# A change to a kernel

A Trainium2 kernel in raw Bass. Each change is traced through the code before it is run; then its result is given, and at the end why.

## The inputs

From the reference program:

~~~python
kernel_name = 'mk_decoder_preln_d1_seqx_r8_20c5a9'
~~~

The reference program's inputs, by name, type and shape:

~~~text
x: float32 [8, 128, 128]
ctx_1024: float32 [8, 128, 128]
L0_attn_Wq: float32 [128, 128]
L0_attn_Wk: float32 [128, 128]
L0_attn_Wv: float32 [128, 128]
L0_attn_Wo: float32 [128, 128]
L0_attn_log_c: float32 []
L0_attn_log_beta: float32 []
L0_xattn_igate_kernel: float32 [384, 4]
L0_xattn_igate_bias: float32 [4]
L0_xattn_fgate_kernel: float32 [384, 4]
L0_xattn_fgate_bias: float32 [4]
L0_xattn_outnorm_scale: float32 [128]
L0_ffn_router_w: float32 [8, 128]
L0_ffn_gate_w: float32 [8, 128, 256]
L0_ffn_gate_b: float32 [8, 256]
L0_ffn_up_w: float32 [8, 128, 256]
L0_ffn_up_b: float32 [8, 256]
L0_ffn_down_w: float32 [8, 256, 128]
L0_ffn_down_b: float32 [8, 128]
~~~

## The kernel

This version passes the check below. Parts that the changes do not touch are left out, as marked.

~~~python
import numpy as np
import concourse.bass as bass
from concourse import mybir
from contextlib import ExitStack
B, S, D = 8, 128, 128
NT = B * S
H, DH = 16, 8
XH, XD = 4, 32
E, F, FC = 8, 256, 2
CB = 4
NCH = B // CB
CT = CB * S
PB = 2
NP = B // PB
PT_ = PB * S
# ... lines 16 to 19 left out
ACT_TAIL = {13: [("front", 0, 0)], 15: [("front", 0, 2)], 16: [("front", 0, 3)], 19: [("front", 0, 4), ("rows", 0)]}
DVE_TAIL = {13: [("front", 0, 0)], 14: [("front", 0, 1)], 18: [("front", 0, 3)], 19: [("rows", 0)]}
PE_TAIL = {14: [("front", 0, 1)], 15: [("front", 0, 2)], 19: [("front", 0, 4), ("rows", 0)]}
HALF = S // 2
NU = 2 * B
UW = 768
SLOTS = 8
# ... lines 27 to 37 left out
B_SEL = 128
# ... lines 39 to 43 left out
def constants():
    c = np.zeros((128, C_TOT), np.float32)
    p = np.arange(128)
    d = p // 4 % DH
    same = lambda f: f[:, None] == f[None, :]
    c[:, C_ID:C_ID + 128] = np.eye(128)
    c[:, C_BLK:C_BLK + 128] = same(p // 32) & same(p % 4)
    c[:, C_CM:C_CM + HALF] = np.where(np.arange(HALF)[None, :] > (p % HALF)[:, None], FAR, 0.0)
# ... lines 52 to 69 left out
    for part in range(3):
        b[8 * part:8 * part + 8, B_SEL:B_SEL + 8] = np.eye(8)
        for i in range(2):
            for j in range(2):
                at = B_SEL2 + i * S + j * HALF
                b[8 * part + 4 * i + 2 + j, at:at + HALF] = 1.0
# ... lines 76 to 79 left out
def head_rows():
    p = np.arange(128)
    return (8 * (p // 32 % 2) + 2 * (p % 4) + p // 64) * DH + p // 4 % DH
def stack_rows():
    r = np.zeros((128, 4, PT_), np.float32)
    row = np.arange(128)
    r[(row // DH % SLOTS == 6) & (row % DH >= 3) & (row % DH < 6)] = 1.0
    return r.astype(mybir.dt.np(mybir.dt.bfloat16))
def decoder_layer(nc, x, ctx, ctx_t, wq_t, wk_t, wv_t, wo_t, log_c, log_beta, ig_k, ig_b, fg_k, fg_b,
# ... lines 89 to 91 left out
    u8, u32 = mybir.dt.uint8, mybir.dt.uint32
    ALU, ACT, AX = mybir.AluOpType, mybir.ActivationFunctionType, mybir.AxisListType
    es = ExitStack()
    with es:
        def sb(name, shape, dt=fp32):
            return es.enter_context(nc.sbuf_tensor(name, shape, dt))
        def over(old, shape, dt=fp32, at=0):
            n = int(np.prod(shape[1:]))
            axes = " ".join("abcd"[:len(shape) - 1])
            flat = old[0:shape[0], at:at + n]
            flat = flat if dt == fp32 else flat.bitcast(dt)
# ... lines 103 to 109 stand in the diff
        cb = sb("cb", [128, B_TOT], bf16)
        ident = cf[:, C_ID:C_ID + 128]
        ident_b = cb[:, B_ID:B_ID + 128]
        headblk = cf[:, C_BLK:C_BLK + 128]
        col = lambda k, p=slice(0, 128): cf[p, C_COL + k:C_COL + k + 1]
        x_sb = sb("x_sb", [128, B, D])
        x1 = x_sb
# ... lines 117 to 141 left out
        qk_sq = over(proj_mem, [128, 2, CT], at=2 * CT)
        wn = over(proj_mem, [128, 2, CT], at=4 * CT)
        r1 = over(proj_mem, [128, 2, CT], at=6 * CT)
# ... lines 145 to 148 left out
        u1 = sb("u1", [128, 2, CT], bf16)
        split_mem = sb("split_mem", [128, NCH * SLOTS * CT])
        split = [split_mem[:, n * SLOTS * CT:(n + 1) * SLOTS * CT].bitcast(bf16)
                 .rearrange("p (s n t) -> p s n t", s=2, n=SLOTS) for n in range(NCH)]
        ctxT = over(split_mem, [128, NT], at=2048)
        ksl = sb("ksl", [128, CT], bf16)
        nsl = sb("nsl", [128, NCH, CT], bf16)
# ... lines 156 to 162 stand in the diff
        sqn = sb("sqn", [128, UW])
        wt = over(dist_mem, [128, 2, UW], at=4 * UW)
        da = over(dist_mem, [128, 2, UW], at=6 * UW)
        prod = over(dist_mem, [128, 2, UW], at=8 * UW)
        lp = sb("lp", [128, UW])
        m_ge = sb("m_ge", [128, 2, UW], u8)
        m_gt = sb("m_gt", [128, 2, UW], u8)
# ... lines 170 to 175 left out
        o_sb = sb("o_sb", [128, H, DH + 1])
        o_rec = sb("o_rec", [128, H])
        o_n = sb("o_n", [128, PB, H, DH])
        oT = sb("oT", [128, 128])
        xblk = [over(split_mem, [128, CB, XH, S]), over(dist_mem, [128, CB, XH, S], at=4 * NT)]
        frow = over(split_mem, [36, 2, CT], at=3072)
        lf = over(proj_mem, [4, CT], at=4 * CT)
        cs = over(proj_mem, [4, CT], at=5 * CT)
        runmax_all = [over(w1_mem, [128, CT], at=c * CT) for c in range(NCH)]
        runmax = [t[0:4, :] for t in runmax_all]
        arow = over(proj_mem, [36, CT], at=7 * CT)
        aT = sb("aT", [128, NCH, CB, 36])
        enm = sb("enm", [128, NCH, CB, XH])
        dT = over(split_mem, [128, 2, XH, S], at=4096)
        cT = over(split_mem, [128, 2, XH, S], at=5120)
        hs = over(dist_mem, [128, CB, XH, XD + 1], at=6 * NT)
        hden = sb("hden", [128, 3, CB * XH])
        hn = over(split_mem, [128, CB * XH, XD], at=6144)
        hc = over(split_mem, [128, CB * XH, XD], at=6656)
        hq = over(split_mem, [128, CB * XH, XD], at=7168)
        hst = over(dist_mem, [128, 8, CB * XH], at=6 * NT + 640)
        lg = sb("lg", [128, CB, E])
        top = sb("top", [128, CB, 8])
        topi = sb("topi", [128, CB, 8], u32)
# ... lines 200 to 205 left out
        xlo = sb("xlo", [128, NT], fp32r)
        whi = sb("whi", [128, 2, 2, F], fp32r)
        wlo = sb("wlo", [128, 2, 2, F], fp32r)
        sil = over(dist_mem, [128, 2, CT], at=3 * NT)
        hT = over(dist_mem, [128, 4, CT], at=4 * NT)
        P1 = es.enter_context(nc.psum_tensor("P1", [128, 2, 512], fp32))
        P2 = es.enter_context(nc.psum_tensor("P2", [128, 2, 512], fp32))
# ... lines 213 to 219 stand in the diff
                 "shift_done oT_done ge_done da_done sel_done prod_done dist_done nm_done o_copied o_done "
                 "x1_done gt_done causal_done nmT_full t_full pv_done oT_full wo_full g_full abs_done l1p_done "
                 "a_done rT_full aT_done enm_done ex_full dT_done cT_done hs_done hq_done hr_done lg_full "
# ... lines 223 to 233 stand in the diff
                self.i, self.k = i, k
            def __add__(self, d):
                return At(self.i, self.k + d)
            def __sub__(self, d):
                return At(self.i, self.k - d)
            def there(self):
                return self.i is not None or 0 <= self.k < NU
            def n(self, more=0):
                v = self.k + more
                if self.i is None:
                    return v if v > 0 else None
                assert v > 0, "a wait on a register stays above zero"
                return self.i * 4 + v
            def batch(self, more=0):
                v = 2 * (self.k // 4) + (self.k % 2) + more
                if self.i is None:
                    return v
                assert v > 0, "a wait on a register stays above zero"
                return self.i * 2 + v
            def ends_batch(self):
                return self.k % 4 >= 2 and self.there()
        def wait(eng, name, n):
            if n is None or (isinstance(n, int) and n <= 0):
                return
# ... lines 258 to 270 stand in the diff
        def linker(eng, name):
            count = [0]
            def link(ins):
                count[0] += 1
                ins.then_inc(sm[name], 1)
                eng.wait_ge(sm[name], count[0])
            return link
        NO = {(k, c): 2 * k + c for k in range(3) for c in range(NCH)}
        def chunk(t, c):
            return t[:, c * CB:(c + 1) * CB, :]
        def tok(t, c, b=None):
# ... lines 282 to 306 stand in the diff
            return (P1 if m < CB else P3)[:, m % 2, :]
        def cross_bank(m):
            return (PO, PM)[m % 2][:, :] if m < CB else P1[:, m % 2, :]
        def back_banks(c):
            return (PM[:, :], PO[:, :]) if c == 0 else (P3[:, 0, :], P3[:, 1, :])
        @block.sync
        def _(sp):
            xv = x.rearrange("b s d -> s b d")
            sp.dma_start(chunk(x_sb, 0), xv[:, 0:CB, :]).then_inc(x_in[0], 16)
            sp.dma_start(cf[:, :], const_f).then_inc(sm["cf_in"], 16)
            sp.dma_start(wq_sb[:, :], wq_t).then_inc(sm["wqkv_in"], 16)
            sp.dma_start(wk_sb[:, :], wk_t).then_inc(sm["wqkv_in"], 16)
            sp.dma_start(wv_sb[:, :], wv_t).then_inc(sm["wqkv_in"], 16)
            sp.dma_start(par[:, 0:1], log_c.to_broadcast([128, 1])).then_inc(sm["par_in"], 16)
            sp.dma_start(par[:, 1:2], log_beta.to_broadcast([128, 1])).then_inc(sm["par_in"], 16)
            sp.dma_start(cb[:, :], const_b).then_inc(sm["cb_in"], 16)
            sp.dma_start(chunk(x_sb, 1), xv[:, CB:B, :]).then_inc(x_in[1], 16)
            for k in range(2):
                sp.dma_start(sn_[k][:, :, :], stack_init).then_inc(sm["stack0"], 16)
            sp.dma_start(wo_sb[:, :], wo_t).then_inc(sm["misc_in"], 16)
            sp.dma_start(rw[:, :], router_t).then_inc(sm["misc_in"], 16)
            sp.dma_start(db[:, :], down_b).then_inc(sm["misc_in"], 16)
            sp.dma_start(gub[:, 0, :], gate_b).then_inc(sm["misc_in"], 16)
            sp.dma_start(gub[:, 1, :], up_b).then_inc(sm["misc_in"], 16)
            sp.dma_start(gb[0:4, :], ig_b).then_inc(sm["misc_in"], 16)
            sp.dma_start(gb[32:36, :], fg_b).then_inc(sm["misc_in"], 16)
            sp.dma_start(scale_row[:, :], norm_scale.to_broadcast([128, D])).then_inc(sm["misc_in"], 16)
            sp.wait_ge(sm["init_done"], 1)
            sp.dma_start(wg_raw[:, :, 0:4], ig_k.rearrange("(t p) h -> p t h", p=128)).then_inc(sm["misc_in"], 16)
            sp.dma_start(wg_raw[:, :, 32:36], fg_k.rearrange("(t p) h -> p t h", p=128)).then_inc(sm["misc_in"], 16)
            sp.wait_ge(sm["stack0"], 32)
            def store_q(n, done):
# ... lines 339 to 391 stand in the diff
                             chunk(acc, c)).then_inc(sm["out_done"], 16)
            sp.wait_ge(sm["out_done"], 16 * NCH)
        @block.gpsimd
        def _(pool):
            link = linker(pool, "chain_p")
            pool.memset(eps_col[:, :], LN_EPS)
            pool.memset(wg_raw[:, :, :], 0.0).then_inc(sm["init_done"], 1)
            link(pool.memset(vab[:, :, :, :], 0.0))
            for k in range(2):
                va = vab[:, :, k, 0:72].rearrange("p b (h n) -> p b h n", n=DH + 1)
                link(pool.memset(va[:, :, :, DH], 1.0))
                vb = vab[:, :, k, 72:144].rearrange("p b (i q n) -> p b i q n", i=4, q=2)
                link(pool.memset(vb[0:HALF, :, :, 0, DH], 1.0))
                link(pool.memset(vb[HALF:128, :, :, 1, DH], 1.0))
            pool.memset(shift[:, :], 0.0)
            pool.memset(ctx1[:, :, :, XD], 1.0).then_inc(sm["init_done"], 1)
            pool.wait_ge(sm["cb_in"], 16)
            for c in range(NCH):
                pool.tensor_copy(split[c][:, 0, 7, :], cb[:, B_SLOT:B_SLOT + 1].to_broadcast([128, CT]))
                pool.tensor_copy(split[c][:, 1, 6, :], cb[:, B_SLOT + 1:B_SLOT + 2].to_broadcast([128, CT]))
            for c in range(NCH):
                for s in range(2):
                    pool.wait_ge(sm["split_c"], 2 * c + s + 1)
                    first_mid, low = ((3, 5), (2, 0))[s]
# ... lines 416 to 423 stand in the diff
                        row = dist[:, g.k % 4, i * 384:(i + 1) * 384]
                        wideq = row[:, 0:256].rearrange("p (j n) -> p j n", j=2)[:, :, HALF:128]
                        near = row[:, 256:384].rearrange("p (j n) -> p j n", j=2)
                        cm = cf[:, C_CM:C_CM + HALF].unsqueeze(1).broadcast_to([128, 2, HALF])
# ... lines 428 to 434 stand in the diff
                    pass_waits(pool)
                    pool.tensor_scalar(m_gt[:, g.k % 2, :], e2[:, g.k % 2, :], 4.0 - ATT_EPS, None,
                                       ALU.is_gt).then_inc(sm["gt_done"], 1)
            def zeros(s):
# ... lines 439 to 460 stand in the diff
            pool.wait_ge(sm["exp_in"], 48)
            def prepare(z, e, slot):
                w = wgu[:, bass.ds(e, 1), :, :].rearrange("p a g f -> p (a g f)")
                hi = whi[:, slot].rearrange("p g f -> p (g f)")
                lo = wlo[:, slot].rearrange("p g f -> p (g f)")
                if not isinstance(z, int) or z >= 2:
                    pool.wait_ge(sm["gu_full"], z * 2 - 2)
                pool.tensor_copy(hi, w).then_inc(sm["whi_done"], 1)
                pool.wait_ge(sm["whi_done"], z + 1)
                pass_waits(pool)
                pool.tensor_tensor(lo, w, hi, ALU.subtract).then_inc(sm["w_ready"], 1)
            prepare(0, 0, 0)
            prepare(1, 1, 1)
            with pool.Fori(1, E // 2) as i:
                for j in range(2):
                    prepare(i * 2 + j, i * 2 + j, j)
            with pool.Fori(0, E // 2) as i:
# ... lines 478 to 480 left out
        def _(act):
# ... lines 482 to 484 left out
            def parameters():
                act.wait_ge(sm["cf_in"], 16)
                act.wait_ge(sm["par_in"], 32)
# ... lines 488 to 490 left out
            def rstd_start(n, var, eps, done, before, store):
                act.wait_ge(sm[before], n)
                link(A(store[0], var, ACT.Ln, bias=eps))
                A(store[1], store[0], ACT.Exp, scale=-0.5).then_inc(sm[done], 1)
# ... lines 495 to 498 left out
            def evacuate_xT(n, src, dst):
                act.wait_ge(sm["tr_full"], n + 1)
                A(dst, src, ACT.Copy).then_inc(sm["xT_done"], 1)
# ... lines 502 to 506 left out
            for c in range(NCH):
                wait(act, "split_b", 2 * c)
                wait(act, "nrm_full", 2 * c)
                for s in range(2):
                    act.wait_ge(sm["qk_full"], 2 * c + s + 1)
                    sign = 1.0 if s == 0 else -2.0
                    A(split[c][:, s, 0:3, :] if s == 0 else split[c][:, s, 1:6:2, :],
# ... lines 514 to 527 left out
                for k in range(2):
                    va = vab[:, c * CB:(c + 1) * CB, k, 0:72].rearrange("p b (h n) -> p b h n", n=DH + 1)
                    A(va[:, :, :, 0:DH], P3[:, 0, :].rearrange("p (b k h n) -> p b k h n", b=CB, k=2, h=8)[:, :, k, :, :],
                      ACT.Copy)
                    for i in range(2):
                        vb = vab[:, c * CB:(c + 1) * CB, k, 72 + 36 * i:108 + 36 * i].rearrange(
                            "p b (j q n) -> p b j q n", j=2, q=2)
                        lo = P3[0:HALF, 0, :].rearrange("p (b m q j n) -> p b m q j n", b=CB, m=4, q=2, j=2)
                        hi = P3[HALF:128, 1, 0:256].rearrange("p (b m j n) -> p b m j n", b=CB, m=4, j=2)
                        A(vb[0:HALF, :, :, 0, 0:DH], lo[:, :, 2 * k + i, 0, :, :], ACT.Copy)
                        last = A(vb[HALF:128, :, :, 1, 0:DH], hi[:, :, 2 * k + i, :, :], ACT.Copy)
                last.then_inc(sm["v_done"], 1)
            def step(s):
                u, t = s + 1, s - 3
                p = u.k % 2
                ps1, ps2 = (P[:, :, 0:384] for P in (P1, P2))
                def row(t, w=None):
                    r = t[:, :] if w is None else t[:, w, :]
                    return r.rearrange("p (i n) -> p i n", i=2)
                if u.there():
                    wait(act, "d2_full", u.n(1))
                    for w in ("l1_done", "ge_done", "prod_done", "gt_done"):
                        wait(act, w, u.n(-1))
                    A(row(e2, p), ps1, ACT.Relu).then_inc(sm["e2_done"], 1)
                if u.there():
                    wait(act, "e2_done", u.n(1))
                    wait(act, "da_done", u.n(-1))
                    A(l1[:, p, :], e2[:, p, :], ACT.Ln, scale=LN_SHIFT, bias=col(K_SEPS)).then_inc(sm["l1_done"], 1)
                if t.there():
                    wait(act, "t_full", t.n(1))
                    wait(act, "pv_done", t.n(-1))
                    A(row(pT, t.k % 2), P3[:, :, 0:384], ACT.Exp, scale=nbeta[:, :]).then_inc(sm["pT_done"], 1)
                x = s - 5
                if x.ends_batch():
                    act.wait_ge(sm["oT_full"], x.batch(1))
                    A(oT[:, :], PM[:, 0:128], ACT.Copy).then_inc(sm["oT_done"], 1)
                if u.there():
                    wait(act, "n1_full", u.n(1))
                    wait(act, "wt_done", u.n())
                    A(row(sqn), ps2, ACT.Square, scale=col(K_R8), bias=col(K_R8)).then_inc(sm["sqn_done"], 1)
                if s.there():
                    wait(act, "prod_done", s.n(1))
                    wait(act, "ds_done", s.n())
                    A(lp[:, :], prod[:, s.k % 2, :], ACT.Ln, scale=16.0).then_inc(sm["lp_done"], 1)
                if u.there():
                    wait(act, "sqn_done", u.n(1))
                    wait(act, "prod_done", u.n(-1))
                    A(wt[:, p, :], sqn[:, :], ACT.Square, bias=col(K_HALF)).then_inc(sm["wt_done"], 1)
                t = s - 2
                if t.there():
                    wait(act, "nmT_full", t.n(1))
                    wait(act, "t_full", t.n())
                    A(shift[0:24, :], PM[0:24, 0:64].bitcast(bf16), ACT.Copy).then_inc(sm["shift_done"], 1)
                if s.there():
                    wait(act, "lp_done", s.n(1))
                    wait(act, "t_full", s.n(-3))
                    A(dist[:, s.k % 4, :], lp[:, :], ACT.Exp, scale=0.5).then_inc(sm["ds_done"], 1)
            def front(c, k):
# ... lines 586 to 591 left out
                if k == (2 if c == 0 else 5):
                    act.wait_ge(sm["xblk0"], c + 1)
                    for h in range(XH):
                        r = slice(h * XD, (h + 1) * XD)
                        last = A(xblk[c][r, :, h, :], front_banks(c)[0][r, :].rearrange("p (b s) -> p b s", b=CB), ACT.Copy)
                    last.then_inc(sm["blk_done"], 1)
                if k == 3:
                    act.wait_ge(sm["g_full"], c + 1)
                    fr = slice(32, 36)
# ... lines 601 to 610 left out
            def rows(m):
# ... lines 612 to 637 left out
            def silu(z, e):
                for f in range(FC):
                    n = z * 2 + (f + 1)
                    act.wait_ge(sm["gu_full"], n)
                    wait(act, "h_done", n - 2)
                    P = (P1, P2)[f]
                    pass_waits(act)
                    A(sil[:, f, :], P[:, 0, :], ACT.Silu,
                      bias=gub[:, 0, bass.ds(e * FC + f, 1)]).then_inc(sm["sil_done"], 1)
            def after(s):
# ... lines 648 to 654 stand in the diff
            rows(3)
            front(1, 2)
            front(1, 3)
            front(1, 5)
            back(0, 0)
            back(0, 1)
            front(1, 4)
            rows(4)
            rows(5)
            back(0, 2)
            rows(6)
            rows(7)
# ... lines 667 to 674 left out
            with act.Fori(2, E) as e:
                silu(e + E, e)
        @block.vector
        def _(dve):
            link = linker(dve, "chain_d")
            V = dve
            V.memset(sq_[0][:, :, :, :], 0.0)
            V.memset(sq_[1][:, :, :, :], 0.0).then_inc(sm["zeroed"], 1)
            def parameters():
                dve.wait_ge(sm["par_in"], 32)
                dve.wait_ge(sm["cf_in"], 16)
# ... lines 686 to 696 left out
            def inverse_root(var, eps, t, half, r):
                i32 = mybir.dt.int32
                link(V.tensor_scalar(t, var, eps, None, ALU.add))
                V.tensor_scalar(half, var, eps, -0.5, ALU.add, ALU.mult)
                link(V.tensor_scalar(r.bitcast(i32), t.bitcast(i32), 1, None, ALU.logical_shift_right))
                link(V.tensor_scalar(r.bitcast(i32), r.bitcast(i32), -1, 0x5F3759DF, ALU.mult, ALU.add))
                for _ in range(3):
                    link(V.tensor_tensor(t, r, r, ALU.mult))
                    link(V.tensor_tensor(t, t, half, ALU.mult))
# ... lines 706 to 728 left out
            for c in range(NCH):
                for s in range(2):
                    sp_ = split[c][:, s]
                    first = sp_[:, s, :]
# ... lines 733 to 735 left out
                    V.tensor_tensor(r1[:, s, :], qkf[:, s, :], first, ALU.subtract).then_inc(sm["split_b"], 1)
                    dve.wait_ge(sm["split_b"], 2 * c + s + 1)
                    V.tensor_copy(mid, r1[:, s, :].unsqueeze(1).broadcast_to([128, 2, CT])).then_inc(sm["split_c"], 1)
                for s in range(2):
# ... lines 740 to 742 left out
                    dst = split[c][:, 0, 6, :] if s == 0 else ksl[:, :]
                    last = V.scalar_tensor_tensor(dst, u1[:, s, :], col(K_G2), w1[:, s, :], ALU.mult, ALU.add)
                    if s == 0:
                        last.then_inc(sm["qsplit_done"], 1)
                    else:
                        link(last)
                V.tensor_scalar(split[c][:, 1, 7, :], ksl[:, :], col(K_M3), None, ALU.mult)
                V.tensor_scalar(nsl[:, c, :], ksl[:, :], col(K_M36), None, ALU.mult).then_inc(sm["split_done"], 1)
            def step(s):
# ... lines 752 to 756 left out
                if t.ends_batch():
                    wait(dve, "pv_done", t.n(1))
                    bl = t.k % 2
                    if bl:
                        wait(dve, "o_done", t.batch())
                    o = PO[:, bl * 144:(bl + 1) * 144].rearrange("p (h n) -> p h n", n=DH + 1)
# ... lines 763 to 773 left out
                if t.ends_batch():
                    dve.wait_ge(sm["o_copied"], t.batch(1))
                    V.reciprocal(o_rec[:, :], o_sb[:, :, DH]).then_inc(sm["o_rec_done"], 1)
# ... lines 777 to 789 left out
                if t.ends_batch():
                    dve.wait_ge(sm["o_rec_done"], t.batch(1))
                    V.tensor_tensor(o_n[:, bl, :, :], o_sb[:, :, 0:DH],
                                    o_rec[:, :].unsqueeze(2).broadcast_to([128, H, DH]), ALU.mult).then_inc(sm["o_done"], 1)
# ... lines 794 to 798 left out
                if t.ends_batch():
                    dve.wait_ge(sm["wo_full"], t.batch(1))
                    b = bass.ds(t.batch(1) - 1, 1)
# ... lines 802 to 822 left out
            def front(c, k):
                n = NO[1, c]
                if k == 0:
                    if c == 0:
                        dve.wait_ge(sm["misc_in"], 160)
# ... lines 828 to 833 left out
                if k == 3:
                    fr = slice(32, 36)
# ... lines 836 to 839 left out
                    for b in range(CB):
                        cols = slice(b * S, (b + 1) * S)
                        last = V.tensor_tensor_scan(cs[:, cols], col(K_1, slice(0, 4)).to_broadcast([4, S]), lf[:, cols], 0.0, ALU.mult, ALU.add)
                    link(last)
                if k == (3 if c == 0 else 5):
# ... lines 845 to 847 left out
                    for b in range(CB):
                        cols = slice(b * S, (b + 1) * S)
                        last = V.tensor_tensor_scan(runmax[c][:, cols], arow[0:4, cols], arow[0:4, cols], -3e38, ALU.max, ALU.max)
                    link(last)
                    V.tensor_tensor(arow[32:36, :], cs[:, :], runmax[c][:, :], ALU.add).then_inc(sm["a_done"], 1)
            def rows(m):
# ... lines 854 to 932 left out
            def hidden(z, e, slot):
                for f in range(FC):
# ... lines 935 to 937 left out
                    V.scalar_tensor_tensor(hT[:, 2 * slot + f, :], (P1, P2)[f][:, 1, :],
                                           gub[:, 1, bass.ds(e * FC + f, 1)], sil[:, f, :], ALU.add,
                                           ALU.mult).then_inc(sm["h_done"], 1)
            def weigh(z, e, c, slot):
# ... lines 942 to 946 left out
                P = (PO, PM)[slot]
                for b in range(CB):
                    t = c * CB + b
                    last = V.scalar_tensor_tensor(acc[:, t, :], P[:, b * D:(b + 1) * D], wts[:, t, bass.ds(e, 1)],
                                                  acc[:, t, :], ALU.mult, ALU.add)
                last.then_inc(sm["y_done"], 1)
            def after(s):
# ... lines 954 to 960 stand in the diff
            outs(0)
            rows(2)
            outs(1)
            outs(2)
            rows(3)
            outs(3)
            back(0, 0)
# ... lines 968 to 970 left out
            rows(4)
            back(0, 2)
            rows(5)
# ... lines 974 to 976 left out
            rows(6)
            outs(5)
            rows(7)
# ... lines 980 to 993 left out
            with dve.Fori(0, (E - 2) // 2) as i:
# ... lines 995 to 999 left out
        def _(pe):
            def mm(out_, lhsT, rhs, start=True, stop=True, **more):
                return nc.tensor.matmul(out_, lhsT, rhs, start=start, stop=stop, **more)
            def transpose_rows(n, P):
                pe.wait_ge(sm["xn_done"], CB * (n + 1))
                for b in range(CB):
                    last = mm(P[:, b * S:(b + 1) * S], xn[:, b, :], ident, is_transpose=True)
                last.then_inc(sm["tr_full"], 1)
            pe.wait_ge(sm["cf_in"], 16)
            pe.wait_ge(sm["wqkv_in"], 48)
            others = wv_sb[:, :].rearrange("p (m q n) -> p m q n", m=4, q=2)[:, :, 1, :]
            for c in range(NCH):
# ... lines 1012 to 1014 left out
                for s, w in enumerate((wq_sb, wk_sb)):
                    wait(pe, "sq_done", 2 * c)
                    mm(P1[:, s, :], w[:, :], tok(xT, c)).then_inc(sm["qk_full"], 1)
                if c == 0:
                    transpose_rows(NO[0, 1], PM)
                wait(pe, "v_done", c)
                for b in range(CB):
                    mm(P3[:, 0, b * S:(b + 1) * S], tok(xT, c, b), wv_sb[:, :])
                for b in range(CB):
                    last = mm(P3[HALF:128, 1, b * 64:(b + 1) * 64], tok(xT, c, b)[:, 0:HALF], others)
                last.then_inc(sm["v_full"], 1)
                wait(pe, "wn_done", 2 * c)
                for s in range(2):
                    pe.wait_ge(sm["sq_done"], 2 * c + s + 1)
                    mm(P2[:, s, :], headblk, qk_sq[:, s, :]).then_inc(sm["nrm_full"], 1)
            def scores(u, P, right, done):
                k, bl = u.k % 4 // 2, u.k % 2
                keys = bl * S
                for g in range(4):
                    i, j = g // 2, g % 2
                    q = [sq_[k][:, (g * PB + bl) * 2 + m].rearrange("p h t -> p (h t)") for m in range(2)]
                    mm(P[:, i, j * S:(j + 1) * S], q[1], right[k][:, g, keys:keys + S])
                    last = mm(P[:, i, 2 * S + j * HALF:2 * S + (j + 1) * HALF], q[0], right[k][:, g, keys:keys + HALF])
                last.then_inc(sm[done], 1)
# ... lines 1039 to 1058 stand in the diff
                if t.ends_batch():
                    pe.wait_ge(sm["oT_done"], t.batch(1))
                    mm(PM[:, 0:128], oT[:, :], wo_sb[:, :]).then_inc(sm["wo_full"], 1)
                t = s - 3
# ... lines 1063 to 1069 stand in the diff
                    elif v == 3:
                        o = t.batch()
                    else:
                        o = None
                    if o is not None:
                        wait(pe, "o_copied", o)
                    out_ = PO[:, bl * 144:(bl + 1) * 144]
                    for i in range(2):
                        for j in range(2):
                            for h in range(2):
# ... lines 1080 to 1086 stand in the diff
                            dst = out_[0:HALF, first * 9:first * 9 + 36].rearrange("p (q n) -> p q n", n=18)[:, :, 0:9] \
                                if first * 9 + 36 <= 144 else None
                            if dst is None:
# ... lines 1090 to 1096 stand in the diff
                    wait(pe, "nm_done", t.n(1))
                    wait(pe, "shift_done", t.n())
                    x_ = s - 5
                    if x_.ends_batch():
                        wait(pe, "x1_done", x_.batch(1))
                    mm(PM[0:24, 0:64].bitcast(bf16), nmp[:, :, :].rearrange("p a b -> p (a b)"), ident_b,
                       is_transpose=True).then_inc(sm["nmT_full"], 1)
                t = s - 2
                if t.there():
                    wait(pe, "shift_done", t.n(1))
                    wait(pe, "pT_done", t.n())
                    for i in range(2):
                        for q in range(3):
                            cols = slice(q * S, (q + 1) * S)
                            mm(P3[:, i, cols], dist[:, t.k % 4, i * 384 + q * S:i * 384 + (q + 1) * S], ident,
                               stop=False, is_transpose=True)
                            at = B_SEL + 4 * i + q
                            pick = cb[:, at:at + 1].to_broadcast([128, S]) if q < 2 \
                                else cb[:, B_SEL2 + i * S:B_SEL2 + (i + 1) * S]
                            last = mm(P3[:, i, cols], pick, shift[:, :], start=False)
                    last.then_inc(sm["t_full"], 1)
                t = s - 4
                if t.ends_batch():
# ... lines 1120 to 1125 left out
                    mm(PM[:, 0:128], o_n[:, t.k % 2, :, :].rearrange("p h n -> p (h n)"), ident, is_transpose=True).then_inc(sm["oT_full"], 1)
            pe.wait_ge(sm["init_done"], 2)
            pe.wait_ge(sm["cb_in"], 16)
            pe.wait_ge(sm["misc_in"], 160)
            def front(c, k):
                if k == 1:
                    pe.wait_ge(sm["e2_done"] if c == 0 else sm["pT_done"], NU)
                    transpose_rows(NO[1, c], front_banks(c)[0])
                if k == 2:
                    pe.wait_ge(sm["ctx_in"], 32)
# ... lines 1136 to 1138 left out
                    mm(G[0:36, :], wg[:, 0, :], tok(xT, c), stop=False)
                    mm(G[0:36, :], wg[:, 1, :], tok(ctxT, c), start=False).then_inc(sm["g_full"], 1)
                if k == 4:
                    pe.wait_ge(sm["blk_done"], c + 1)
                    pe.wait_ge(sm["a_done"], c + 1)
                    for b in range(CB):
                        last = mm(front_banks(c)[0][:, b * 36:(b + 1) * 36], arow[:, b * S:(b + 1) * S], ident[0:36, 0:36], is_transpose=True)
                    last.then_inc(sm["rT_full"], 1)
            def rows(m):
                c, b = m // CB, m % CB
                if b == 0:
                    pe.wait_ge(sm["aT_done"], c + 1)
                    pe.wait_ge(sm["sel_done"], NU)
                if m % CB >= 2:
                    pe.wait_ge(sm["dT_done"], m - 1)
                for h in range(XH):
                    mm(exp_bank(m)[:, h * S:(h + 1) * S], ident_b, cb[:, B_MASK:B_MASK + S], stop=False)
                    pick = cf[:, C_NSEL + h:C_NSEL + h + 1].to_broadcast([128, S])
                    last = mm(exp_bank(m)[:, h * S:(h + 1) * S], pick, runmax_all[c][:, b * S:(b + 1) * S],
# ... lines 1158 to 1160 left out
                mm(P2[:, m % 2, :], tok(ctxT, c, b), xblk[c][:, b].rearrange("p h s -> p (h s)")).then_inc(sm["qk2_full"], 1)
            def outs(m):
# ... lines 1163 to 1171 left out
                for h in range(XH):
                    last = mm(cross_bank(m)[:, h * 33:(h + 1) * 33], cT[:, m % 2, h, :], ctx1[:, m, h, :])
                last.then_inc(sm["hh_full"], 1)
            def back(c, k):
# ... lines 1176 to 1179 left out
                if k == 6:
                    pe.wait_ge(sm["xT_done"], NO[2, c] + 1)
                    for b in range(CB):
                        last = mm(U[:, b * E:(b + 1) * E], tok(x3T, c, b), rw[:, :])
                    last.then_inc(sm["lg_full"], 1)
                if k == 8:
                    pe.wait_ge(sm["wts_done"], c + 1)
                    for b in range(CB):
                        last = mm(T[0:E, b * S:(b + 1) * S], wts[:, c * CB + b, :], ident, is_transpose=True)
                    last.then_inc(sm["wT_full"], 1)
                if k == 9:
                    pe.wait_ge(sm["lg_done"], c + 1)
                    pe.wait_ge(sm["wT_done"], c + 1)
                    for b in range(CB):
                        last = mm(U[:, b * D:(b + 1) * D], wtsT[:, b * S:(b + 1) * S], db[:, :])
                    last.then_inc(sm["bias_full"], 1)
            def gate_up(z, c, slot):
                pe.wait_ge(sm["w_ready"], z + 1)
                if isinstance(z, int) and z == 0:
                    pe.wait_ge(sm["exp_in"], 48)
# ... lines 1200 to 1202 left out
                for f in range(FC):
                    wait(pe, "h_done", z * 2 + (f - 1))
                    P = (P1, P2)[f]
                    for g in range(2):
                        cols = slice(f * 128, (f + 1) * 128)
                        mm(P[:, g, :], whi[:, slot, g, cols], tok(xhi, c), stop=False)
                        mm(P[:, g, :], whi[:, slot, g, cols], tok(xlo, c), start=False, stop=False)
                        last = mm(P[:, g, :], wlo[:, slot, g, cols], tok(xhi, c), start=False)
                    last.then_inc(sm["gu_full"], 1)
            def down(z, e, slot):
# ... lines 1213 to 1218 left out
                for b in range(CB):
                    for f in range(FC):
                        last = mm(P[:, b * D:(b + 1) * D], hT[:, 2 * slot + f, b * S:(b + 1) * S],
                                  wd[:, bass.ds(e * FC + f, 1), :].rearrange("p a d -> p (a d)"),
                                  start=(f == 0), stop=(f == FC - 1))
                last.then_inc(sm["y_full"], 1)
            def after(s):
# ... lines 1226 to 1232 stand in the diff
            rows(3)
            outs(1)
            front(1, 1)
            outs(2)
            front(1, 2)
            outs(3)
            front(1, 4)
            rows(4)
            rows(5)
            rows(6)
            outs(4)
            outs(5)
            rows(7)
# ... lines 1246 to 1258 left out
            with pe.Fori(0, (E - 2) // 2) as i:
# ... lines 1260 to 1263 left out
def kernel(**inputs):
# ... lines 1265 to 1286 left out
    args = [nc.dram_tensor(n, v.shape, mybir.dt.from_np(v.dtype), kind="ExternalInput").ap() for n, v in arrays.items()]
    out = nc.dram_tensor("out", (B, S, D), mybir.dt.float32, kind="ExternalOutput").ap()
# ... lines 1289 to 1291 left out
~~~

## The check

Each version is built for the chip and then run in the instruction-level simulator with its race detector on. The run must end, and the outputs must be finite and agree with the reference within bounds. A version can fail by a data race, a semaphore race, a deadlock, NaN or inf, wrong values, a read of memory that it has not written, or a refusal by the build. The simulator fills memory that was never written with NaN and refuses most reads of bytes that still belong to an earlier tile. The race detector takes semaphore waits and drains, with what follows from them, as order. Queue order serves between TensorE's matmuls and transposes, except in the row-tile case below; on another engine it does not order a compute instruction's write after an earlier compute instruction's read, whatever the distance. It also counts as data races, when nothing orders them, two engines on one PSUM bank and 32-partition quadrant, reads included; two matmuls from different row tiles of one tiling mode into one bank and quadrant; and two Pool instructions in which different Q7 cores both read or both write the same 16 partitions, the cores being counted from each operand's start partition. A wait on an engine's compute instruction covers its earlier compute instructions. Most reads of SBUF or PSUM bytes last written under another tensor's name are refused, padding included.

## Change 1, to the kernel above

~~~diff
--- before.py
+++ after.py
@@ -103,7 +103,7 @@
             return flat.rearrange(f"p ({axes}) -> p {axes}", **dict(zip("abcd", shape[1:])))
         def sem(name):
             return es.enter_context(nc.semaphore(name))
-        q_dram = nc.dram_tensor("q_split", [NP, 4, SLOTS, DH, 4, PT_], bf16, kind="Internal").ap()
+        q_dram = nc.dram_tensor("q_split", [NP, SLOTS, 2, 2, DH, 4, PT_], bf16, kind="Internal").ap()
         k_dram = nc.dram_tensor("k_split", [NP, SLOTS, 2, 2, DH, 4, PT_], bf16, kind="Internal").ap()
         n_dram = nc.dram_tensor("n_split", [NP, 2, 2, DH, 4, PT_], bf16, kind="Internal").ap()
         cf = sb("cf", [128, C_TOT])
@@ -156,7 +156,7 @@
         vab = sb("vab", [128, B, 2, 144])
         sk_, sn_ = ([sb(f"{n}{k}", [128, 4, PT_], bf16) for k in range(2)] for n in ("stk", "stn"))
         sq_ = [sb(f"stq{k}", [128, 8 * PB, 2, HALF], bf16) for k in range(2)]
-        v_st = [sb(f"v_st{k}", [128, PB, 144]) for k in range(2)]
+        sq_land = sb("sq_land", [128, 4, PT_], bf16)
         dist_mem = sb("dist_mem", [128, 10 * UW])
         e2 = over(dist_mem, [128, 2, UW])
         l1 = over(dist_mem, [128, 2, UW], at=2 * UW)
@@ -213,7 +213,7 @@
         P3 = es.enter_context(nc.psum_tensor("P3", [128, 2, 512], fp32))
         PO = es.enter_context(nc.psum_tensor("PO", [128, 512], fp32))
         PM = es.enter_context(nc.psum_tensor("PM", [128, 512], fp32))
-        names = ("cf_in par_in cb_in wqkv_in misc_in ctx_in exp_in stack0 v0_in v1_in out_done qsplit_done "
+        names = ("cf_in par_in cb_in wqkv_in misc_in ctx_in exp_in stack0  out_done qsplit_done "
                  "q0_stored k0_stored n0_stored mv_done r0_done xn_done tr_full xT_done v_full nrm_full qkf_done "
                  "sq_done v_done wn_done split_b split_c split_done low_done par_a coef_done init_done chain_a "
                  "chain_d chain_p d2_full n1_full e2_done l1_done sqn_done wt_done lp_done ds_done pT_done "
@@ -223,11 +223,12 @@
                  "lg_done re_done rexp_done wts_done wT_full wT_done bias_full acc_done xhl_done w_ready "
                  "whi_done gu_full sil_done h_done y_full y_done qk_full par_ln o_rec_done nm0_done nm1_done "
                  "nm2_done nm3_done qk2_full hh_full hc_done hvar_done xhi_done wg_done xblk0 passed blk_done "
-                 "zeroed").split()
+                 "zeroed spread_done").split()
         sm = {n: sem(n) for n in names}
         x_in = [sem(f"x_in{c}") for c in range(NCH)]
         stored = [sem(f"stored{p}") for p in range(NP)]
         stack_in = [sem(f"stack_in{k}") for k in range(2)]
+        land_in = sem("land_in")
         block = es.enter_context(nc.Block())
         class At:
             def __init__(self, i, k):
@@ -258,13 +259,8 @@
             eng.wait_ge(sm[name], n)
         def pass_waits(eng):
             eng.sem_inc(sm["passed"], 1)
-        def steps(eng, step, first, last, lo, hi, after):
-            for s in range(first, lo):
-                step(At(None, s))
-            with eng.Fori(0, (hi - lo + 1) // 4) as i:
-                for j in range(4):
-                    step(At(i, lo + j))
-            for s in range(hi + 1, NU + 5):
+        def steps(step, first, last, after):
+            for s in range(first, NU + 5):
                 if s <= last:
                     step(At(None, s))
                 after(s)
@@ -282,25 +278,28 @@
             return t[:, c * CT:(c + 1) * CT] if b is None else t[:, c * CT + b * S:c * CT + (b + 1) * S]
         def wide(t, *shape):
             return t.broadcast_to(list(shape))
-        def load_stack(sp, bp, k, first=False):
-            n = bass.ds(bp, 1)
-            half = [slice(j * HALF, (j + 1) * HALF) for j in range(2)]
-            if first:
-                sp.wait_ge(sm["q0_stored"], 64)
+        def load_queries(sp, bp, k):
+            if bp == 0 and k == 0:
+                sp.wait_ge(sm["q0_stored"], 16)
+            else:
+                sp.wait_ge(sm["spread_done"], 2 * bp + k)
             for j in range(2):
-                q = q_dram[n, 2 * j + k].rearrange("a s d g (m t) -> (a s d) (g m) t", t=HALF)
-                sp.dma_start(sq_[k][half[j], :, j, :], q).then_inc(stack_in[k], 16)
+                half = slice(j * HALF, (j + 1) * HALF)
+                sp.dma_start(sq_land[half, :, :], q_dram[bp, :, j, k].rearrange("s d g t -> s d (g t)")).then_inc(land_in, 16)
+        def load_keys(sp, bp, k, first=False):
             if first:
                 sp.wait_ge(sm["k0_stored"], 16)
+            else:
+                sp.wait_ge(sm["d2_full"], bp * 4 + (2 * k - 2))
+                sp.wait_ge(sm["n1_full"], bp * 4 + (2 * k - 2))
             for j in range(2):
-                sp.dma_start(sk_[k][half[j], :, :], k_dram[n, :, j, k].rearrange("a s d g t -> (a s) d (g t)")).then_inc(stack_in[k], 16)
+                half = slice(j * HALF, (j + 1) * HALF)
+                sp.dma_start(sk_[k][half, :, :], k_dram[bp, :, j, k].rearrange("s d g t -> s d (g t)")).then_inc(stack_in[k], 16)
             if first:
                 sp.wait_ge(sm["n0_stored"], 16)
             for j in range(2):
                 last = slice(j * HALF + HALF - DH, (j + 1) * HALF)
-                sp.dma_start(sn_[k][last, :, :], n_dram[n, j, k].rearrange("a d g t -> (a d) (g t)")).then_inc(stack_in[k], 16)
-        def load_values(sp, bp, k):
-            sp.dma_start(v_st[k][:, :, :], vab[:, bass.ds(bp * PB, PB), k, :]).then_inc(sm[f"v{k}_in"], 16)
+                sp.dma_start(sn_[k][last, :, :], n_dram[bp, j, k].rearrange("d g t -> d (g t)")).then_inc(stack_in[k], 16)
         def front_banks(c):
             return (P1[:, 0, :], P1[:, 1, :]) if c == 0 else (P3[:, 0, :], P3[:, 1, :])
         def exp_bank(m):
@@ -339,53 +338,43 @@
                 sp.wait_ge(sm["qsplit_done"], n // 2 + 1)
                 sp.wait_ge(sm["low_done"], n // 2 * 2 + 2)
                 cols = slice(n % 2 * PT_, (n % 2 + 1) * PT_)
-                for jk in range(4):
-                    rows = slice(jk * 32, (jk + 1) * 32)
-                    sp.dma_start(q_dram[n, jk].rearrange("s d g t -> (d g) s t"),
-                                 split[n // 2][rows, 0, :, cols]).then_inc(done, 16)
+                sp.dma_start(q_dram[n].rearrange("s j k d g t -> (j k d g) s t"),
+                             split[n // 2][:, 0, :, cols]).then_inc(done, 16)
             def store_kn(n, k_done, n_done):
                 sp.wait_ge(sm["split_done"], n // 2 + 1)
                 cols = slice(n % 2 * PT_, (n % 2 + 1) * PT_)
                 sp.dma_start(k_dram[n].rearrange("s j k d g t -> (j k d g) s t"),
                              split[n // 2][:, 1, :, cols]).then_inc(k_done, 16)
                 sp.dma_start(n_dram[n].rearrange("j k d g t -> (j k d g) t"), nsl[:, n // 2, cols]).then_inc(n_done, 16)
-            def next_stack(bp, k):
-                sp.wait_ge(sm["d2_full"], bp * 4 + (2 * k - 2))
-                sp.wait_ge(sm["n1_full"], bp * 4 + (2 * k - 2))
-                load_stack(sp, bp, k)
-            def next_values(bp, k):
-                sp.wait_ge(sm["pv_done"], bp * 4 + (2 * k - 2))
-                load_values(sp, bp, k)
             store_q(0, sm["q0_stored"])
             store_kn(0, sm["k0_stored"], sm["n0_stored"])
-            sp.wait_ge(sm["zeroed"], 1)
             for k in range(2):
-                load_stack(sp, 0, k, first=True)
+                load_queries(sp, 0, k)
+                load_keys(sp, 0, k, first=True)
             store_q(1, stored[1])
             store_kn(1, stored[1], stored[1])
-            sp.wait_ge(sm["v_done"], 1)
-            for k in range(2):
-                load_values(sp, 0, k)
-            sp.wait_ge(stored[1], 96)
-            next_stack(1, 0)
+            sp.wait_ge(stored[1], 48)
+            load_queries(sp, 1, 0)
+            load_keys(sp, 1, 0)
             for n in range(2, NP):
                 store_q(n, stored[n])
                 store_kn(n, stored[n], stored[n])
-            next_stack(1, 1)
+            load_queries(sp, 1, 1)
+            load_keys(sp, 1, 1)
             for n in range(2, NP):
-                sp.wait_ge(stored[n], 96)
-            sp.wait_ge(sm["v_done"], 2)
+                sp.wait_ge(stored[n], 48)
             sp.dma_start(ctx_sb[:, :, :], ctx.rearrange("b s d -> s b d")).then_inc(sm["ctx_in"], 16)
             sp.dma_start(ctxT[:, :], ctx_t).then_inc(sm["ctx_in"], 16)
+            load_queries(sp, 2, 0)
             sp.dma_start(wgu[:, :, 0, :], gate_w.rearrange("e d f -> d e f")).then_inc(sm["exp_in"], 16)
             sp.dma_start(wgu[:, :, 1, :], up_w.rearrange("e d f -> d e f")).then_inc(sm["exp_in"], 16)
             sp.dma_start(wd[:, :, :], down_w.rearrange("e (c f) d -> f (e c) d", c=FC)).then_inc(sm["exp_in"], 16)
-            with sp.Fori(2, NP) as bp:
-                for k in range(2):
-                    next_stack(bp, k)
-                    next_values(bp - 1, k)
-            for k in range(2):
-                next_values(NP - 1, k)
+            for bp in range(2, NP):
+                load_keys(sp, bp, 0)
+                load_queries(sp, bp, 1)
+                load_keys(sp, bp, 1)
+                if bp + 1 < NP:
+                    load_queries(sp, bp + 1, 0)
             for c in range(NCH):
                 sp.wait_ge(sm["y_done"], E * (c + 1))
                 sp.dma_start(out.rearrange("b s d -> s b d")[:, c * CB:(c + 1) * CB, :],
@@ -416,8 +405,23 @@
                     pool.tensor_tensor(split[c][:, s, low, :], r1[:, s, :], split[c][:, s, first_mid, :],
                                        ALU.subtract).then_inc(sm["low_done"], 1)
             pool.wait_ge(sm["cf_in"], 16)
+            def spread(bp, k):
+                pool.wait_ge(land_in, 32 * (2 * bp + k + 1))
+                wait(pool, "n1_full", 4 * bp + 2 * k - 2 if bp else 0)
+                words = sq_land[:, :, :].rearrange("p g t -> p (g t)").bitcast(u32).rearrange("p (a t) -> p a t", t=HALF // 2)
+                to = sq_[k][:, :, :, :].rearrange("p a j t -> p (a j t)").bitcast(u32).rearrange(
+                    "p (a j t) -> p a j t", j=2, t=HALF // 2)
+                for j in range(2):
+                    half = slice(j * HALF, (j + 1) * HALF)
+                    link(pool.tensor_copy(to[half, :, j, :], words[half]))
+                pool.sem_inc(sm["spread_done"], 1)
+            pool.wait_ge(sm["zeroed"], 1)
+            spread(0, 0)
+            spread(0, 1)
             def step(s):
-                g = s - 1
+                if s % 2 == 1 and 4 <= s + 3 < NU:
+                    spread((s + 3) // 4, (s + 3) % 4 // 2)
+                g = At(None, s - 1)
                 if g.there():
                     wait(pool, "dist_done", g.n(1))
                     for i in range(2):
@@ -428,7 +432,7 @@
                         pool.tensor_tensor(wideq, wideq, cm, ALU.add)
                         last = pool.tensor_tensor(near, near, cm, ALU.add)
                     last.then_inc(sm["causal_done"], 1)
-                g = s + 1
+                g = At(None, s + 1)
                 if g.there():
                     wait(pool, "e2_done", g.n(1))
                     wait(pool, "dist_done", g.n(-1))
@@ -439,22 +443,17 @@
                 if s == 5:
                     for n in range(NP):
                         if n == 0:
-                            pool.wait_ge(sm["q0_stored"], 64)
+                            pool.wait_ge(sm["q0_stored"], 16)
                             pool.wait_ge(sm["k0_stored"], 16)
                             pool.wait_ge(sm["n0_stored"], 16)
                         else:
-                            pool.wait_ge(stored[n], 96)
+                            pool.wait_ge(stored[n], 48)
                     pool.memset(arow[:, :], 0.0)
                     pool.memset(w1_mem[:, :], 0.0)
                     pool.memset(xblk[0][:, :, :, :], 0.0).then_inc(sm["xblk0"], 1)
-            for s in range(-1, 7):
-                step(At(None, s))
+            for s in range(-1, NU + 1):
+                step(s)
                 zeros(s)
-            with pool.Fori(0, 2) as i:
-                for j in range(4):
-                    step(At(i, 7 + j))
-            for s in range(15, NU + 1):
-                step(At(None, s))
             pool.memset(xblk[1][:, :, :, :], 0.0).then_inc(sm["xblk0"], 1)
             pool.wait_ge(sm["ctx_in"], 32)
             pool.tensor_copy(ctx1[:, :, :, 0:XD], ctx_sb[:, :, :].rearrange("p b (h d) -> p b h d", h=XH)).then_inc(sm["par_a"], 1)
@@ -648,7 +647,7 @@
                 stages = dict(front=front, rows=rows, back=back)
                 for stage, *which in ACT_TAIL.get(s, ()):
                     stages[stage](*which)
-            steps(act, step, -1, NU + 4, 5, 12, after)
+            steps(step, -1, NU + 4, after)
             rows(1)
             front(1, 0)
             rows(2)
@@ -954,7 +953,7 @@
                 stages = dict(front=front, rows=rows, outs=outs, back=back)
                 for stage, *which in DVE_TAIL.get(s, ()):
                     stages[stage](*which)
-            steps(dve, step, -1, NU + 4, 5, 12, after)
+            steps(step, -1, NU + 4, after)
             rows(1)
             front(1, 0)
             front(1, 1)
@@ -1039,20 +1038,24 @@
             def pair_count(u, each):
                 m = (u.k // 4 + 1) * each
                 return m if u.i is None else u.i * each + m
+            def stack_index(u):
+                m = 2 * (u.k // 4) + u.k % 4 // 2 + 1
+                return m if u.i is None else u.i * 2 + m
             def step(s):
                 u = s + 1
                 if u.there():
                     wait(pe, "sel_done", u.n())
                     wait(pe, "wn_done", 4)
                     k = u.k % 4 // 2
-                    pe.wait_ge(stack_in[k], pair_count(u, 96))
+                    pe.wait_ge(stack_in[k], pair_count(u, 64))
                     pass_waits(pe)
                     scores(u, P2, sn_, "n1_full")
                 u = s + 2
                 if u.there():
                     wait(pe, "e2_done", u.n())
                     k = u.k % 4 // 2
-                    pe.wait_ge(stack_in[k], pair_count(u, 96))
+                    pe.wait_ge(stack_in[k], pair_count(u, 64))
+                    pe.wait_ge(sm["spread_done"], stack_index(u))
                     pass_waits(pe)
                     scores(u, P1, sk_, "d2_full")
                 t = s - 5
@@ -1063,7 +1066,8 @@
                 if t.there():
                     wait(pe, "pT_done", t.n(1))
                     k, bl = t.k % 4 // 2, t.k % 2
-                    pe.wait_ge(sm[f"v{k}_in"], pair_count(t, 16))
+                    b = t.k // 4 * PB + bl
+                    wait(pe, "v_done", b // CB + 1)
                     v = t.k % 4
                     if v == 0:
                         o = t.batch()
@@ -1080,7 +1084,7 @@
                                 head = 2 * (4 * k + 2 * i + j) + h
                                 hl = 2 * (2 * i + j) + h
                                 w = pT[:, t.k % 2, i * 384 + j * S + h * HALF:i * 384 + j * S + (h + 1) * HALF]
-                                mm(out_[HALF:128, head * 9:head * 9 + 9], w, v_st[k][:, bl, hl * 9:hl * 9 + 9])
+                                mm(out_[HALF:128, head * 9:head * 9 + 9], w, vab[:, b, k, hl * 9:hl * 9 + 9])
                         for h in range(2):
                             w = pT[:, t.k % 2, i * 384 + 2 * S + h * HALF:i * 384 + 2 * S + (h + 1) * HALF]
                             first = 2 * (4 * k + 2 * i) + h
@@ -1090,7 +1094,7 @@
                                 dst = out_[0:HALF, (first - 1) * 9:(first - 1) * 9 + 36].rearrange(
                                     "p (q n) -> p q n", n=18)[:, :, 9:18]
                             at = 72 + 36 * i + 18 * h
-                            last = mm(dst, w, v_st[k][:, bl, at:at + 18].rearrange("p (q n) -> p q n", q=2))
+                            last = mm(dst, w, vab[:, b, k, at:at + 18].rearrange("p (q n) -> p q n", q=2))
                     last.then_inc(sm["pv_done"], 1)
                 t = s - 2
                 if t.there():
@@ -1226,7 +1230,7 @@
                 stages = dict(front=front, rows=rows, outs=outs, back=back)
                 for stage, *which in PE_TAIL.get(s, ()):
                     stages[stage](*which)
-            steps(pe, step, -2, NU + 4, 5, 12, after)
+            steps(step, -2, NU + 4, after)
             rows(1)
             rows(2)
             outs(0)
~~~

### Trace

1. Hunks in order.
- `q_dram` takes the layout of `k_dram`, [NP, 8, 2, 2, 8, 4, 256].
- `v_st` goes; `sq_land` [128, 4, 256] bf16 comes.
- `v0_in`, `v1_in` go; `spread_done`, `land_in` come.
- `steps` loses its `Fori`; all steps are unrolled.
- `load_stack` splits into `load_queries` (into `sq_land`) and `load_keys`; `load_values` goes.
- Sync queue: one query store, new counts 16 and 48; waits on `zeroed`, `v_done` and `pv_done` go.
- Pool: `spread` copies `sq_land` into `sq_[k]` as u32; `zeros` counts change; the loop is unrolled.
- ACT, DVE and PE calls to `steps` change.
- PE: `stack_in` count 64, a wait on `spread_done`, values read from `vab` behind `v_done`.

2. Does the new store keep the query mapping? Before, rows `jk*32` held (d g) and went to `q_dram[n, jk]`, and the load used `2 * j + k`. Now `"s j k d g t -> (j k d g) s t"` puts partition (2j+k)*32 + 4d + g at [s, j, k, d, g]. The same rows meet the same place. The load `q_dram[bp, :, j, k]` gives 8*8 rows of 1024 elements to 64 partitions of 4*256, the form `k_dram` uses. Mapping holds.

3. Does `spread` give the old layout? Old: `(g m)` with t = 64, index g*4 + bl*2 + m, block `j`. New: `sq_land` row is 1024 bf16, 512 words, viewed as a = 16, t = 32 words (64 bf16), so a = g*4 + bl*2 + m. `to` is 2048 bf16, 1024 words, as 16 × 2 × 32. `to[half, :, j, :]` and `words[half]` are both [64, 16, 32]. PE reads `(g * PB + bl) * 2 + m`, equal to a. The blocks not written stay zero from the DVE memsets; `pool.wait_ge(sm["zeroed"], 1)` stands on the second memset and covers the first.

4. Is a u32 copy on Pool exact? Both operands are SBUF, the same dtype, 4-byte aligned. A conversion through fp32 would round the low bf16 of each word. The Trainium skill's VectorE page describes moving bf16 as INT32 with the same bytes, on VectorE; its GPSIMD page says ordinary elementwise arithmetic is fp32, and does not state a 32-bit copy. A same-dtype copy has no arithmetic in it, so this reads as a byte move, but a margin of doubt remains.

5. Count increments. `store_q` + `store_kn` on `stored[n]`: 16 + 32 = 48, as waited. `q0_stored` 16. `load_keys`: two key and two n DMAs, 64, as `pair_count(u, 64)`. `land_in`: 32 per load; `spread(bp, k)` waits 32*(2bp+k+1): 32, 64, 96, up to 256 for (3,1).

6. Can increments of two loads mix on `land_in`? `load_queries(0,1)` waits `spread_done` 1, which Pool posts after its wait on 32 and after both linked copies. The next load therefore starts after the earlier wait, and after the reads of `sq_land`. For `stack_in[k]`, `load_keys(1,0)` waits d2_full and n1_full 2, which PE reaches only past its wait on 64. No mixing.

7. `pool.sem_inc(sm["spread_done"], 1)` is a sequencer instruction; could it fire before the copies land? `link` makes each copy increment `chain_p` and then waits for that count, so both have completed. This closes the hazard.

8. Q7 cores: the copy on `half` 64:128 starts at partition 64, so other cores serve it than serve full-width instructions. Before it stands the half-0 copy, from partition 0 and thus with the cores of the full-width work before it, and its link wait covers all earlier Pool work. After it, its own link wait precedes the next instruction.

9. Write after read in `sq_[k]`: `spread(1,0)` waits n1_full 2. The last readers are d2(1) in PE step -1 and n1(1) in step 0; the wait on n1(1) covers both. `spread(2,1)` waits 8: n1(7), with d2(7) a step earlier. For `spread(3,1)` it is 12. For bp 0 there are no earlier readers.

10. Read after write: d2(u) waits `stack_index`: u = 0 → 1, 2 → 2, 4 → 3, 14 → 8. n1(u) runs one step after d2(u), so queue order carries it. Pool spreads at s = 1, 3, 5, 7, 9, 11 for (1,0) to (3,1); s = 13 gives 16, not below NU. Eight spreads in all.

11. Deadlock? SP blocks at `load_queries(0,1)` until Pool has finished both chunks' lows; those need x, weights and constants, whose DMAs were issued earlier. Middle: Pool step s waits n1_full s+1, that is n1(s) in PE step s-1, which needs sel(s-1). The matching gt comes from Pool step s-2. PE's steps up to s-2 need causal of s-4 at most, from Pool step s-3. No return edge. On SP, `load_keys(1,0)` needs n1(1); `load_queries(1,1)` needs spread (1,0), whose land load came before; `load_keys(1,1)` needs n1(3), before d2(4) in step 2, and d2(3) from step 1. `load_queries(2,0)` needs spread 4 at Pool step 3, n1_full 4. The last: `load_queries(3,1)` needs spread 7, then `load_keys(3,1)` needs n1_full 12. Each is met by earlier work. DVE's left-out step lines are unchanged.

12. Values: `b = t.k // 4 * PB + bl` gives 0, 1, 0, 1, 2, 3, … as the copies did. `v_done` b // 4 + 1 covers ACT's writes; Pool's ones and zeros are linked and behind `init_done` 2. `vab` holds its own memory under one name.

13. Did the removed `v_done` 2 guard the ctx load? SP has waited d2_full 4; d2(3) waited e2_done 3, and those ACT instructions follow both v evacuations. The order survives. The removed `pv_done` waits served only `v_st`. Queries of pairs 2 and 3 load after `stored` 48 for both.

14. Unrolling: `At(None, s)` takes integer paths; `wait` drops None and nonpositive counts. `after(s)` now also runs below 13, where the tail tables have no key. `zeros` acts at s = 5 only. SBUF shrinks: 2304 bytes out, 2048 in.

15. No printed line yields a fault. The riskiest access is Pool's rewrite of `sq_[k]`, closed by `wait(pool, "n1_full", …)` and by PE's `spread_done` wait. The remaining doubt is the u32 copy of step 4, which would show as wrong values. Forecast: it passes.

Verdict before the run: it passes the check (chance of passing: 80 in 100).

### Result

The version passed the check. It also gave the right result on a Trainium2 chip.

## Why change 1 passed

A near version failed with a data race:

~~~text
RaceCondition: Serialization hazard (Pool instruction with Q7 core 4 reading SBUF partitions 64-79 then Pool instruction with Q7 core 0 reading SBUF partitions 64-79): the earlier instruction is Pool instruction #24 and engine Pool is only synchronized with Pool instructions through #22 when the current instruction issues; two Q7 cores both reading, or both writing, the same 16 SBUF partitions at the same time can corrupt data and hang the Pool engine (seen on trn2 hardware). Make the Pool engine wait for the earlier instruction's completion before it issues the current one.
Earlier instruction:
[cut]
~~~

From that version to this one:

~~~diff
--- before.py
+++ after.py
@@ -414,6 +414,6 @@
                 for j in range(2):
                     half = slice(j * HALF, (j + 1) * HALF)
-                    last = pool.tensor_copy(to[half, :, j, :], words[half])
-                last.then_inc(sm["spread_done"], 1)
+                    link(pool.tensor_copy(to[half, :, j, :], words[half]))
+                pool.sem_inc(sm["spread_done"], 1)
             pool.wait_ge(sm["zeroed"], 1)
             spread(0, 0)
~~~

The riskiest place is `spread`'s second copy. `words[half]` with `half` = 64:128 starts at partition 64, so Q7 core 0 serves partitions 64-79. In Pool's full-width instructions, which start at partition 0, core 4 serves them. That cores count from the operand's start partition, and that two cores on the same 16 partitions are a hazard, comes from the check's rules and the message.

The line that keeps it right is `link(pool.tensor_copy(to[half, :, j, :], words[half]))`. The half-0 copy uses the same cores as the full-width work, and its wait on `chain_p` covers all earlier Pool work before the half-1 copy issues.

The near version had no wait between the copies, only `last.then_inc(sm["spread_done"], 1)`. Its message says core 4 then core 0 read partitions 64-79, with Pool synchronized only through #22 while the earlier instruction is #24. The source lines are not named. Likely #24 is chunk 1's last `low` subtraction: the `land_in` wait passes after `q0_stored`, whose store waits for `low_done` 2, chunk 0's two only.

Moving the increment to `pool.sem_inc(sm["spread_done"], 1)` is safe because each linked copy has been waited for first.

The trace in hindsight. Step 8 decided it: it named the half-1 copy's different cores and the half-0 copy's link wait, the exact fault of the near version. Step 7 rightly closed the sequencer increment.

The counts recount: 48, 64, `land_in` up to 256, eight spreads, `n1_full` 2 to 12, 2304 bytes against 2048.

Step 4 rested on a guess that the u32 copy on Pool moves bytes unchanged; the simulator pass and the right result on the chip settle that doubt for this data. Step 11 rested partly on DVE step lines left out, taken as unchanged; the run ended.

To carry over. When a change adds Pool instructions that start at another partition than their Pool neighbours, count the Q7 cores from each operand's start and look for a completion wait between the overlapping ones; a semaphore increment that Pool does not wait on, itself or through a chain of waits that leads back to Pool, orders nothing there.
